# A change to a kernel

A Trainium2 kernel in Tile for eight cores. Each change is traced through the code before it is run; then its result is given, and at the end why.

## The inputs

From the reference program:

~~~python
kernel_name = 'mk_prb_d1_jaxref_r2_9d93a5'
~~~

The reference program's inputs, by name, type and shape, before any split over the cores:

~~~text
L0_attn_x: bfloat16 [2, 4096, 512]
L0_attn_A_ssm: bfloat16 [512, 16]
L0_attn_B_ssm: bfloat16 [512, 16]
L0_attn_C_ssm: bfloat16 [512, 16]
L0_attn_D_ssm: bfloat16 [512]
L0_attn_scale1: bfloat16 [512]
L0_attn_scale2: bfloat16 [512]
L0_attn_w1: bfloat16 [512, 2048]
L0_attn_b1: bfloat16 [2048]
L0_attn_w2: bfloat16 [2048, 512]
L0_attn_b2: bfloat16 [512]
L0_ffn_w_gate: bfloat16 [1408, 512]
L0_ffn_w_up: bfloat16 [1408, 512]
L0_ffn_w_down: bfloat16 [512, 1408]
~~~

## The kernel

This version passes the check below.

~~~python
import ml_dtypes
import numpy as np
import concourse.bass as bass
from concourse import mybir
from concourse.libnrt import (
    PhysicalAddress,
    get_dma_mask_from_physical,
    logical_to_physical_core_id,
)
BF = mybir.dt.bfloat16
F32 = mybir.dt.float32
U16 = mybir.dt.uint16
ALU = mybir.AluOpType
AF = mybir.ActivationFunctionType
AX = mybir.AxisListType.X
ET = mybir.EngineType
ALL = [list(range(8))]
def input_shard_spec():
    all8 = ("core_a", "core_b", "hbm")
    return {
        "L0_attn_x": ("core_a", ("core_b", "hbm"), None),
        "L0_attn_A_ssm": (all8, None),
        "L0_attn_B_ssm": (all8, None),
        "L0_attn_C_ssm": (all8, None),
        "L0_attn_D_ssm": (all8,),
        "L0_attn_scale1": (all8,),
        "L0_ffn_w_gate": ("core_a", ("core_b", "hbm")),
        "L0_ffn_w_up": ("core_a", ("core_b", "hbm")),
        "L0_ffn_w_down": (all8, None),
    }
def _consts():
    eye = np.eye(128, dtype=np.float32)
    mats = np.zeros((128, 128 + 128 + 8 + 512), np.float32)
    mats[:, 0:128] = eye
    mats[:, 128:256] = eye[::-1]
    for p in range(128):
        mats[p, 256 + p // 16] = 1.0
        for m in range(8):
            mats[p, 264 + m * 64:264 + (m + 1) * 64] = 1.0 if m == p // 16 else 0.0
    f = np.zeros((128, 20 + 128 + 129 + 128), np.float32)
    f[:, 0] = -np.arange(128)
    f[:, 2:4] = -1.0 / 512
    f[:, 4:6] = 1.0 / 512
    f[:, 6:8] = 1e-5
    f[:, 8:10] = 1e-6
    f[:, 10:14] = -0.5
    f[:, 14] = -1.0
    f[:, 15] = 1.0
    dt = np.exp(np.linspace(np.log(0.001), np.log(0.1), 16)).astype(np.float32)
    f[:, 20:148] = np.tile(dt, 8)[None]
    f[:, 148:277] = -np.arange(129, dtype=np.float32)[None]
    f[:, 277:405] = eye
    return mats.astype(ml_dtypes.bfloat16), f
def kernel(tc, ins, outs):
    nc = tc.nc
    full = lambda t: t[tuple(slice(None) for _ in t.shape)]
    ins = {k: full(v) for k, v in ins.items()}
    outs = [full(o) for o in outs]
    V, S, G, PE = nc.vector, nc.scalar, nc.gpsimd, nc.tensor
    x_d = ins["L0_attn_x"][0]
    out = outs[0].rearrange("b s d -> (b s) d")
    mats_np, f_np = _consts()
    mats_d = nc.inline_tensor(mats_np)
    f_d = nc.inline_tensor(f_np)
    kr_d = nc.dram_tensor("kr_d", [256, 64], BF)
    PIECES = [(c, 0, 512) for c in range(7)] + [(7, 0, 256), (7, 256, 256)]
    lands = [nc.dram_tensor(f"land{i}", [8, 128, n], BF) for i, (_, _, n) in enumerate(PIECES)]
    from contextlib import ExitStack
    with ExitStack() as es:
        P = es.enter_context(tc.sbuf_pool(name="main", bufs=1))
        ps = es.enter_context(tc.psum_pool(name="ps", bufs=1))
        es.enter_context(tc.manual_schedule(engines={ET.PE, ET.DVE, ET.Activation, ET.Pool, ET.SP}))
        def psum(tag, shape, dt=F32):
            bufs = {"gu": 4, "tp": 2, "mm": 2}[tag]
            return ps.tile(shape, dt, tag=tag, name=tag, bufs=bufs)
        def T(shape, dt=BF, name=None, tag=None, bufs=1):
            return P.tile(shape, dt, name=name, tag=tag or name, bufs=bufs)
        TT, TS = V.tensor_tensor, V.tensor_scalar
        GT = G.tensor_tensor
        act = S.activation
        wraw = T([88, 2, 2, 4, 128], name="wraw", tag="w1")
        for a, k in enumerate(("w_gate", "w_up")):
            (nc.sync, nc.scalar)[a].dma_start(out=wraw[:, :, a], in_=ins[f"L0_ffn_{k}"].rearrange("(u p n) h -> p u n h", u=2, n=4))
        xs = T([128, 8, 512], name="xs")
        xv = x_d.rearrange("(c p) d -> p c d", p=128)
        cm = T([128, mats_np.shape[1]], name="cm")
        cf = T([128, f_np.shape[1]], F32, name="cf")
        nc.sync.dma_start(out=xs[:, 0:2], in_=xv[:, 0:2])
        nc.scalar.dma_start(out=cf[:], in_=f_d[:, :])
        nc.scalar.dma_start(out=cm[:], in_=mats_d[:, :])
        nc.sync.dma_start(out=xs[:, 2:4], in_=xv[:, 2:4])
        nc.sync.dma_start(out=xs[:, 4:8], in_=xv[:, 4:8])
        ident, flip, mask8 = cm[:, 0:128], cm[:, 128:256], cm[:, 256:264]
        maskx = cm[:, 264:776]
        negj = cf[:, 0:1]
        cneg, c512, ceps, ceps6, chalf = (cf[:, 2 * i:2 * i + 2] for i in range(1, 6))
        cm1, c1 = cf[:, 14:15], cf[:, 15:16]
        dtr = cf[:, 20:148]
        iota, idf = cf[:, 148:277], cf[:, 277:405]
        abc = T([8, 3, 128], name="abc")
        for i, k in enumerate("ABC"):
            G.dma_start(out=abc[:, i], in_=ins[f"L0_attn_{k}_ssm"].rearrange("(g m) n -> g (m n)", m=8))
        s1g = T([8, 8], name="s1g")
        G.dma_start(out=s1g[:], in_=ins["L0_attn_scale1"].rearrange("(g m) -> g m", m=8))
        ds = T([1, 2, 64], name="ds")
        G.dma_start(out=ds[:, 0], in_=ins["L0_attn_D_ssm"].unsqueeze(0))
        G.dma_start(out=ds[:, 1], in_=ins["L0_attn_scale1"].unsqueeze(0))
        wgu_t = T([128, 2, 8, 704], name="wgu", tag="wgu")
        wgu = [wgu_t[:, u] for u in range(2)]
        ur = T([128, 8, 512], name="ur", tag="ur")
        ucols = ur[:].rearrange("p r (c m) -> p m (r c)", m=64)
        yr = T([128, 8, 512], name="yr")
        x1v = lambda c: yr[:, :, c * 64:(c + 1) * 64]
        wd = T([128, 8, 704], name="wd")
        xnp = T([128, 8, 4, 16, 8], name="xnp")
        xqT = T([128, 4, 1024], name="xqT")
        us = T([128, 8, 8, 64], name="us", tag="us")
        vp = T([128, 8, 8, 128], name="vp", tag="big1")
        D0 = T([128, 8, 2, 32], F32, name="D0", tag="hT7")
        kr = T([128, 2, 64], name="kr")
        si = T([128, 8, 2, 32], name="si")
        def scales(amax, np_, n, tag, bufs=1):
            s = T([128, n], name=f"s_{tag}", bufs=bufs)
            r = T([128, n], name=f"r_{tag}", bufs=bufs)
            TS(s[0:np_], amax, 1.0 / 6.0, 1e-12, op0=ALU.mult, op1=ALU.max)
            yield
            with nc.allow_low_precision("block scale reciprocal"):
                V.reciprocal(r[0:np_], s[0:np_])
                yield
            return s, r
        def scales_to(s, r, amax):
            TS(s, amax, 1.0 / 6.0, 1e-12, op0=ALU.mult, op1=ALU.max)
            yield
            with nc.allow_low_precision("block scale reciprocal"):
                V.reciprocal(r, s)
                yield
        def round4(xr, m):
            TS(m.bitcast(U16), xr.bitcast(U16), 0x7FFF, None, op0=ALU.bitwise_and)
            yield
            TS(m, m, 64.0, 96.0, op0=ALU.mult, op1=ALU.max)
            yield
            TT(xr, xr, m, op=ALU.add)
            yield
            TT(xr, xr, m, op=ALU.subtract)
            yield
        def gather(i, dst, src):
            inc = cc.remote_dma_broadcast_einops(dst, src, remote_sem=cc.sems[i], repeat="R p f -> S p R f")
            cc.wait_inc(cc.sems[i], inc, acquire=[dst])
        def exchange(i, dst, src):
            inc = cc.remote_dma_broadcast_einops(dst, src, remote_sem=cc.sems[i], rearrange="R p S f -> S p R f")
            cc.wait_inc(cc.sems[i], inc, acquire=[dst])
        def run(*gens):
            live, vals = list(enumerate(gens)), [None] * len(gens)
            while live:
                nxt = []
                for i, g in live:
                    try:
                        next(g)
                        nxt.append((i, g))
                    except StopIteration as e:
                        vals[i] = e.value
                live = nxt
            return vals[0] if len(vals) == 1 else vals
        def w_quant(u, eng):
            raw = wraw[:, u].rearrange("p a n (b j) -> p (a n b) j", j=16)
            wam = T([88, 64], F32, name="wam", bufs=2)
            V.tensor_reduce(wam[:], raw, axis=AX, op=ALU.max, apply_absolute_value=True)
            yield
            s, r = yield from scales(wam[:], 88, 64, "w", 2)
            wx = T([88, 1024], name="wx", tag="sc0", bufs=2)
            wm = T([88, 1024], name="wm", tag="sc1", bufs=2)
            wq = T([88, 1024], name="wq", tag="sc2", bufs=2)
            TT(wx[:].rearrange("p (b j) -> p b j", j=16), raw, r[0:88].unsqueeze(2).broadcast_to([88, 64, 16]), op=ALU.mult)
            yield
            yield from round4(wx[:], wm[:])
            eng.tensor_tensor(wq[:].rearrange("p (c j b) -> p c b j", b=8, j=16), wx[:].rearrange("p (c b j) -> p c b j", b=8, j=16), s[0:88].rearrange("p (c b) -> p c b", b=8).unsqueeze(3).broadcast_to([88, 8, 8, 16]), op=ALU.mult)
            yield
            return wq
        def w_send(u, wq, xr=None):
            wT = T([128, 2, 16, 22], name="wT", tag=("hT3", "hT2")[u])
            tp = psum("tp", [128, 2, 4, 88], BF)
            for a in range(2):
                for n in range(4):
                    PE.transpose(tp[:, a, n], wq[:, (a * 4 + n) * 128:(a * 4 + n + 1) * 128], ident[0:88, 0:88])
            if xr:
                x_tr(xr)
            for a in range(2):
                S.copy(wT[:, a].rearrange("p (pp n) b -> p n pp b", n=4), tp[:, a].rearrange("p n (b pp) -> p n pp b", pp=4))
            gather(u, wgu[u], wT[:].rearrange("p a j b -> p (a j b)"))
        nm = T([128, 8], F32, name="nm")
        vs = T([128, 8], F32, name="vs")
        rstd = T([128, 8], F32, name="rstd")
        kk = T([128, 8], F32, name="kk")
        nb = T([128, 8], F32, name="nb")
        def ln_sum(g):
            for c in (2 * g, 2 * g + 1):
                junk = T([128, 512], name="junk", bufs=1)
                act(junk[:], xs[:, c], AF.Identity, scale=-1.0 / 512, accum_out=nm[:, c:c + 1])
        def ln_sq(g):
            for c in (2 * g, 2 * g + 1):
                junk = T([128, 512], name="junk", bufs=1)
                act(junk[:], xs[:, c], AF.Square, bias=nm[:, c:c + 1], accum_out=vs[:, c:c + 1])
            q = slice(2 * g, 2 * g + 2)
            GT(vs[:, q], vs[:, q], c512, op=ALU.mult)
            GT(rstd[:, q], vs[:, q], ceps, op=ALU.add)
            GT(rstd[:, q], rstd[:, q], chalf, op=ALU.pow)
            GT(nb[:, q], nm[:, q], rstd[:, q], op=ALU.mult)
        fks = {}
        def ln_k(g):
            q = slice(2 * g, 2 * g + 2)
            GT(kk[:, q], rstd[:, q], rstd[:, q], op=ALU.mult)
            GT(kk[:, q], kk[:, q], vs[:, q], op=ALU.mult)
            GT(kk[:, q], kk[:, q], ceps6, op=ALU.add)
            GT(kk[:, q], kk[:, q], chalf, op=ALU.pow)
            for c in (2 * g, 2 * g + 1):
                fks[c] = T([128, 128], name="fk", bufs=4)
                GT(fks[c][:], flip, kk[:, c:c + 1].broadcast_to([128, 128]), op=ALU.mult)
        def ln_xn(g):
            for c in (2 * g, 2 * g + 1):
                act(xnp[:, c], xs[:, c].rearrange("p (k b j) -> p k j b", b=8, j=16), AF.Identity, bias=nb[:, c:c + 1], scale=rstd[:, c:c + 1])
        xn_nat = lambda c: xnp[:, c].rearrange("p k j b -> p k b j")
        def flips(g):
            for c in (2 * g, 2 * g + 1):
                fp = psum("mm", [128, 512])
                PE.matmul(fp[:], fks[c][:], xnp[:, c].rearrange("p k j b -> p (k j b)"), start=True, stop=True)
                S.copy(us[:, :, c, :].rearrange("p (k s) (b j) -> p k s b j", s=2, j=16), fp[:].rearrange("p (k j s b) -> p k s b j", k=4, j=16, s=2))
        def x_quant(c, n):
            cs = slice(c, c + n)
            xam = T([128, 64], F32, name="xam", bufs=2)
            s, r = T([128, 64], name="s_x", bufs=2), T([128, 64], name="r_x", bufs=2)
            m = n * 32
            V.tensor_reduce(xam[:, 0:m].rearrange("p (k b) -> p k b", b=8), xnp[:, cs].rearrange("p c k j b -> p (c k) b j"), axis=AX, op=ALU.max, apply_absolute_value=True)
            yield
            yield from scales_to(s[:, 0:m], r[:, 0:m], xam[:, 0:m])
            xr = T([128, 1024], name="xr", tag="sc0", bufs=2)
            xm = T([128, 1024], name="xm", tag="sc1", bufs=2)
            e = n * 512
            xrv = xr[:, 0:e].rearrange("p (k j b) -> p k j b", j=16, b=8)
            bc = lambda t: t[:, 0:m].rearrange("p (k b) -> p k b", b=8).unsqueeze(2).broadcast_to([128, n * 4, 16, 8])
            TT(xrv, xnp[:, cs].rearrange("p c k j b -> p (c k) j b"), bc(r), op=ALU.mult)
            yield
            yield from round4(xr[:, 0:e], xm[:, 0:e])
            TT(xrv, xrv, bc(s), op=ALU.mult)
            yield
            return c, n, xr
        def x_tr(cnx):
            c, n, xr = cnx
            tp = psum("tp", [128, n, 4, 128], BF)
            for i in range(4 * n):
                PE.transpose(tp[:, i // 4, i % 4], xr[:, i * 128:(i + 1) * 128], ident)
            S.copy(xqT[:, :, c * 128:(c + n) * 128].rearrange("p k (c t) -> p c k t", c=n), tp[:])
        ea = T([8, 128], F32, name="ea", tag="o", bufs=2)
        ac = T([8, 2, 128], F32, name="ac")
        om = T([8, 128], F32, name="om")
        rea = T([8, 128], F32, name="rea", tag="o", bufs=2)
        arow = T([128, 2, 8], F32, name="arow")
        dA128 = T([128, 8], F32, name="dA128")
        mc = T([128, 8, 8], name="mc")
        dsum = T([1, 64], name="dsum")
        ek = T([128, 8, 130], name="ek", tag="hT5")
        toep = T([128, 128, 64], name="toep", tag="big0")
        def par_a():
            act(ea[:], abc[:, 0], AF.Exp)
            act(rea[:], abc[:, 0], AF.Exp, scale=-1.0)
            GT(ac[:, 0], ea[:], dtr[0:8], op=ALU.mult)
        def par_a2():
            act(om[:], ac[:, 0], AF.Exp, scale=-1.0)
            GT(rea[:], rea[:], abc[:, 1], op=ALU.mult)
            GT(rea[:], rea[:], abc[:, 2], op=ALU.mult)
            GT(rea[:].rearrange("g (m n) -> g m n", n=16), rea[:].rearrange("g (m n) -> g m n", n=16), s1g[:].unsqueeze(2).broadcast_to([8, 8, 16]), op=ALU.mult)
            GT(om[:], om[:], rea[:], op=ALU.mult)
            GT(ac[:, 1], rea[:], om[:], op=ALU.subtract)
            GT(dsum[:], ds[:, 0], ds[:, 1], op=ALU.mult)
        def par_b():
            arow_p = psum("mm", [128, 2, 8])
            for i in range(2):
                PE.transpose(arow_p[:, i], ac[:, i], idf[0:8, 0:8])
            S.copy(arow[:], arow_p[:])
            act(dA128[:], arow[:, 0], AF.Exp, scale=-128.0)
            prod = T([128, 8, 129], F32, name="prod", tag="big0")
            GT(prod[:], iota.unsqueeze(1).broadcast_to([128, 8, 129]), arow[:, 0].unsqueeze(2).broadcast_to([128, 8, 129]), op=ALU.mult)
            GT(mc[:], mask8.unsqueeze(1).broadcast_to([128, 8, 8]), arow[:, 1].unsqueeze(2).broadcast_to([128, 8, 8]), op=ALU.mult)
            return prod
        def par_e(prod):
            act(ek[:, :, 0:129], prod[:], AF.Exp)
        def par_k():
            kp = psum("mm", [128, 64])
            for g in range(8):
                PE.matmul(kp[:, 8 * g:8 * g + 8], ek[:, g, 0:128], mc[:, g], start=(g == 0), stop=False)
            PE.matmul(kp[:], ident[0:1, :], dsum[:], start=False, stop=True)
            S.copy(kr[:, 0], kp[:])
            S.dma_start(out=kr_d[127:255, :], in_=kr[:, 0])
        def par_t():
            S.dma_start(out=toep[:].rearrange("p i m -> p (i m)"), in_=bass.AP(kr_d[:, :].tensor, 0, [[64, 128], [1, 8192]]))
        def par_c():
            vt = psum("tp", [128, 8, 128], BF)
            for g in range(8):
                PE.transpose(vt[:, g], ek[:, g, 0:128], ident)
            vpa = vp[:]
            vdiag = bass.AP(vpa.tensor, vpa.offset, [list(vpa.ap[0]), [1024, 8], [144, 8], [1, 16]])
            S.copy(vdiag, vt[:].rearrange("p g (m n) -> p g m n", n=16))
            G.tensor_copy(D0[:, :, :, 1:32], dA128[:].unsqueeze(2).unsqueeze(3).broadcast_to([128, 8, 2, 31]))
        so = T([128, 512], F32, name="so", tag="hT6")
        sm = T([128, 8, 8, 64], name="sm", tag="big1")
        def states():
            zp = psum("mm", [128, 8, 64])
            for g in range(8):
                for m in range(8):
                    PE.matmul(zp[:, g], vp[:, g, m], ucols[:, 8 * g + m], start=(g == 0 and m == 0), stop=(g == 7 and m == 7))
            V.tensor_tensor_scan(so[:], D0[:].rearrange("p a b c -> p (a b c)"), zp[:].rearrange("p a b -> p (a b)"), 0.0, op0=ALU.mult, op1=ALU.add)
            sov = so[:].rearrange("p (g b c) -> p g b c", g=8, b=2)
            for b in range(2):
                TT(si[:, :, b, 1:32], sov[:, :, b, 0:31], arow[:, 1].unsqueeze(2).broadcast_to([128, 8, 31]), op=ALU.mult)
            for g in range(8):
                TT(sm[:, g], si[:, g].rearrange("p b c -> p (b c)").unsqueeze(1).broadcast_to([128, 8, 64]), maskx.rearrange("p (m c) -> p m c", m=8), op=ALU.mult)
        def apply(ys, gs):
            ysv = ys[:].rearrange("p s c m -> p m (s c)")
            for g in gs:
                yp = psum(("mm", "gu")[g % 2], [128, 8, 64])
                for m in range(8):
                    PE.matmul(yp[:, m], toep[:, :, 8 * g + m], ucols[:, 8 * g + m], start=(m == 0), stop=False)
                PE.matmul(yp[:].rearrange("p m c -> p (m c)"), ek[:, g, 1:129], sm[:, g].rearrange("p m c -> p (m c)"), start=False, stop=True)
                S.copy(ysv[:, 8 * g:8 * g + 8], yp[:])
        def wd_quant(h):
            if True:
                raw = wdraw[:, h * 704:(h + 1) * 704].rearrange("p (b j) -> p b j", j=16)
                dam = T([64, 44], F32, name="dam", bufs=2)
                V.tensor_reduce(dam[:], raw, axis=AX, op=ALU.max, apply_absolute_value=True)
                yield
                s, r = yield from scales(dam[:], 64, 44, "d", 2)
                dx = T([64, 704], name="dx", tag="sc0", bufs=2)
                dm = T([64, 704], name="dm", tag="sc1", bufs=2)
                dh = T([64, 704], name="dq", tag="sc2", bufs=2)
                TT(dx[:].rearrange("p (b j) -> p b j", j=16), raw, r[0:64].unsqueeze(2).broadcast_to([64, 44, 16]), op=ALU.mult)
                yield
                yield from round4(dx[:], dm[:])
                TT(dh[:].rearrange("p (h j b) -> p h b j", h=2, j=16), dx[:].rearrange("p (h b j) -> p h b j", h=2, j=16), s[0:64].rearrange("p (h b) -> p h b", h=2).unsqueeze(3).broadcast_to([64, 2, 22, 16]), op=ALU.mult)
                yield
                return dh
        def wd_send(dq):
            wdT = T([128, 11, 64], name="wdT", tag="hT1")
            tp = psum("tp", [128, 11, 64], BF)
            for i in range(11):
                if i == 5:
                    PE.transpose(tp[0:64, 5], dq[0][:, 640:704], ident[0:64, 0:64])
                    PE.transpose(tp[64:128, 5], dq[1][:, 0:64], ident[0:64, 0:64])
                elif i < 5:
                    PE.transpose(tp[:, i], dq[0][:, i * 128:(i + 1) * 128], ident[0:64, 0:64])
                else:
                    PE.transpose(tp[:, i], dq[1][:, i * 128 - 704:i * 128 - 576], ident[0:64, 0:64])
            S.copy(wdT[:], tp[:])
            gather(4, wd[:], wdT[:].rearrange("p a b -> p (a b)"))
        hs, hTs = {}, {}
        def gate_up(c, u, eng, *fill):
            if c not in hs:
                hs[c] = T([128, 1408], name="h", bufs=7)
            h = hs[c]
            for half in range(2):
                gp = psum("gu", [128, 352])
                up = psum("gu", [128, 352])
                for a, pt in enumerate((gp, up)):
                    for k in range(4):
                        PE.matmul(pt[:], xqT[:, k, c * 128:(c + 1) * 128], wgu[u][:, half * 4 + k, a * 352:(a + 1) * 352], start=(k == 0), stop=(k == 3))
                sg = T([128, 352], name="sg", bufs=5)
                act(sg[:], gp[:], AF.Silu)
                ub = T([128, 352], name="ub", bufs=5)
                S.copy(ub[:], up[:])
                qq = half * 2 + u
                eng.tensor_tensor(h[:, qq * 352:(qq + 1) * 352], sg[:], ub[:], op=ALU.mult)
                if half < len(fill):
                    fill[half]()
        def h_quant(c, eng=None):
            h = hs[c]
            hm = T([128, 1408], name="hm", tag="sc1", bufs=2)
            am = T([128, 88], F32, name="am", bufs=2)
            V.tensor_reduce(am[:], h[:].rearrange("p (q j b) -> p q b j", q=4, j=16), axis=AX, op=ALU.max, apply_absolute_value=True)
            yield
            s, r = yield from scales(am[:], 128, 88, "h", bufs=2)
            hv = h[:].rearrange("p (q j b) -> p q j b", q=4, j=16)
            bc = lambda t: t[:].rearrange("p (q b) -> p q b", q=4).unsqueeze(2).broadcast_to([128, 4, 16, 22])
            TT(hv, hv, bc(r), op=ALU.mult)
            yield
            yield from round4(h[:], hm[:])
            (eng or G).tensor_tensor(hv, hv, bc(s), op=ALU.mult)
            yield
        def h_tr(c):
            h = hs[c]
            hT = hTs[c] = T([128, 11, 128], name=f"hT{c}")
            for lo, n in ((0, 6), (6, 5)):
                tp = psum("tp", [128, n, 128], BF)
                for i in range(n):
                    PE.transpose(tp[:, i], h[:, (lo + i) * 128:(lo + i + 1) * 128], ident)
                S.copy(hT[:, lo:lo + n], tp[:])
        ss = T([128, 8], F32, name="ss")
        r2 = T([128, 8], F32, name="r2")
        def a_x1(hf):
            for c in range(4 * hf, 4 * hf + 4):
                yv = x1v(c).rearrange("p (k r) (b j) -> p k r b j", r=2, j=16)
                TT(yv, xnp[:, c].rearrange("p k j (r b) -> p k r b j", r=2), yv, op=ALU.add)
        def a_sq(c):
            junk = T([128, 512], name="junk")
            act(junk[:].rearrange("p (r m) -> p r m", r=8), x1v(c), AF.Square, accum_out=ss[:, c:c + 1])
        def a_r2(hf):
            sl = slice(4 * hf, 4 * hf + 4)
            GT(r2[:, sl], ss[:, sl], cf[:, 4:5].broadcast_to([128, 4]), op=ALU.mult)
            GT(r2[:, sl], r2[:, sl], cf[:, 8:9].broadcast_to([128, 4]), op=ALU.add)
            GT(r2[:, sl], r2[:, sl], cf[:, 10:14], op=ALU.pow)
        def a_h2(hf):
            h2s = []
            for c in range(4 * hf, 4 * hf + 4):
                h2 = T([128, 512], name="h2", tag=("sc0", "sc2")[c % 2], bufs=2)
                h2s.append(h2)
                TS(h2[:].rearrange("p (r m) -> p r m", r=8), x1v(c), r2[:, c:c + 1], None, op0=ALU.mult)
            return h2s
        def a_tr(hf, h2s, ks=range(4)):
            for k in ks:
                tp = psum("tp", [128, 4, 128], BF)
                for i in range(4):
                    PE.transpose(tp[:, i], h2s[i][:, k * 128:(k + 1) * 128], ident)
                act(h2T[:, k, hf * 512:(hf + 1) * 512], tp[:].rearrange("p i t -> p (i t)"), AF.Copy, scale=bs[:, 16 + k:17 + k])
        def a_res(c):
            rv = res[:, c].rearrange("p (r m) -> p r m", r=8)
            GT(res[:, c], xs[:, c], b2b[:], op=ALU.add)
            GT(rv, rv, x1v(c), op=ALU.add)
        gTs = {}
        def mm1(hf, fs):
            for f in fs:
                pt = psum("gu", [128, 512])
                for k in range(4):
                    PE.matmul(pt[:], w1[:, k, f * 128:(f + 1) * 128], h2T[:, k, hf * 512:(hf + 1) * 512], start=(k == 0), stop=(k == 3))
                act(gTs[hf][:, f], pt[:], AF.Gelu, bias=bs[:, f:f + 1])
        def outp(c, piece, lo, n):
            cs = slice(lo, lo + n)
            pt = psum("mm", [128, n])
            for f in range(16):
                PE.matmul(pt[:], gTs[c // 4][:, f, (c % 4) * 128:(c % 4 + 1) * 128], w2[:, f, cs], start=(f == 0), stop=False)
            for i in range(11):
                PE.matmul(pt[:], hTs[c][:, i], wd[:].rearrange("p r (i m) -> p i r m", m=64)[:, i, lo // 64:(lo + n) // 64], start=False, stop=(i == 10))
            o = T([128, n], name="o", bufs=2)
            TT(o[:], pt[:], res[:, c, cs], op=ALU.add)
            for arm in tc.SwitchCoreId([ET.Pool, ET.SP], n=128):
                rank = arm.logical % 8
                node = arm.node_id_4 & 1
                phys = lambda k: logical_to_physical_core_id(arm.logical - rank + k, node, trn_type="TRN2")
                if rank:
                    root = phys(0)
                    pa = PhysicalAddress.from_phys(root)
                    cc.remote_dma(lands[piece][rank, :, :], o[:], remote_sem=cc.sems[5 + piece], pid=pa.pnc, routing_id=pa.rid, dma_engine_mask=get_dma_mask_from_physical(arm.pa.phys, root))
                else:
                    if piece == 0:
                        cc.wait_entry_barrier(synchronizes=[l[:, :, :] for l in lands])
                    tot = sum(bin(get_dma_mask_from_physical(phys(k), arm.pa.phys)).count("1") for k in range(1, 8))
                    cc.wait_inc(cc.sems[5 + piece], tot, acquire=[lands[piece][:, :, :]])
                    nc.sync.dma_start(out=out[c * 128:(c + 1) * 128, cs], in_=o[:])
                    if n == 512:
                        ov = out.rearrange("(r c q p) d -> c q r (p d)", r=8, c=8, q=16)[c]
                        lv = lands[piece][1:8, :, :].rearrange("r (q p) d -> q r (p d)", q=16)
                    else:
                        ov = out[:, cs].rearrange("(r c p) d -> c p r d", r=8, c=8)[c]
                        lv = lands[piece][1:8, :, :].rearrange("r p d -> p r d")
                    nc.sync.dma_start(out=ov[:, 1:8], in_=lv)
        cc = es.enter_context(tc.collective(replica_groups=ALL, shared_outs=[wgu[0], wgu[1], ur[:], yr[:], wd[:], *[l[:, :, :] for l in lands]], sems=14))
        vpz = vp[:].rearrange("p a b c -> p (a b c)").bitcast(mybir.dt.uint32)
        def warm(n):
            for _ in range(n):
                pt = psum("mm", [128, 512])
                PE.matmul(pt[:], ident, xs[:, 0], start=True, stop=True)
        G.memset(kr[:, 1], 0.0)
        nc.sync.dma_start(out=kr_d[0:127, :], in_=kr[0:127, 1])
        wdraw = T([64, 1408], name="wdraw", tag="hT4")
        nc.sync.dma_start(out=wdraw[:], in_=ins["L0_ffn_w_down"])
        G.memset(D0[:], 0.0)
        G.memset(si[:], 0.0)
        ln_sum(0)
        ln_sq(0)
        par_a()
        ln_sum(1)
        wq0 = run(w_quant(0, V))
        ln_xn(0)
        par_a2()
        ln_sq(1)
        ln_k(0)
        w_send(0, wq0)
        prod = par_b()
        warm(7)
        ln_xn(1)
        ln_sum(2)
        flips(0)
        warm(9)
        wq1, xr = run(w_quant(1, V), x_quant(0, 1))
        par_e(prod)
        ln_sq(2)
        w_send(1, wq1, xr)
        ln_k(1)
        gate_up(0, 0, G)
        par_k()
        flips(1)
        ln_xn(2)
        xr, xr23 = run(x_quant(1, 1), x_quant(2, 2))
        x_tr(xr)
        ln_sum(3)
        G.memset(vpz, 0)
        ln_sq(3)
        gate_up(1, 0, G)
        ln_k(2)
        par_t()
        gate_up(0, 1, G)
        ln_xn(3)
        x_tr(xr23)
        gate_up(1, 1, G)
        ln_k(3)
        flips(2)
        gate_up(2, 0, G)
        flips(3)
        exchange(2, ur[:], us[:].rearrange("p s c m -> p s (c m)"))
        xr45 = run(x_quant(4, 2))
        xr67 = run(x_quant(6, 2))
        gate_up(2, 1, G)
        run(h_quant(0, G))
        par_c()
        gate_up(3, 0, G)
        dq0 = run(wd_quant(0))
        x_tr(xr45)
        gate_up(3, 1, G)
        vec20 = T([20, 128], name="vec20")
        S.dma_start(out=vec20[0:16, :], in_=ins["L0_attn_b1"].rearrange("(f p) -> f p", p=128))
        S.dma_start(out=vec20[16:20, :], in_=ins["L0_attn_scale2"].rearrange("(f p) -> f p", p=128))
        b2b = T([128, 512], name="b2b")
        S.dma_start(out=b2b[:], in_=ins["L0_attn_b2"].unsqueeze(0).broadcast_to([128, 512]))
        bs = T([128, 20], F32, name="bs")
        states()
        dq1 = run(wd_quant(1))
        gate_up(4, 0, G)
        h_tr(0)
        x_tr(xr67)
        w1 = T([128, 4, 2048], name="w1")
        S.dma_start(out=w1[:], in_=ins["L0_attn_w1"].rearrange("(k p) f -> p k f", p=128))
        gate_up(4, 1, G)
        ys = T([128, 8, 8, 64], name="ys", tag="us")
        apply(ys, range(8))
        exchange(3, yr[:], ys[:].rearrange("p s c m -> p s (c m)"))
        wd_send([dq0, dq1])
        vp20 = psum("tp", [128, 20], BF)
        PE.transpose(vp20[:], vec20[:], ident[0:20, 0:20])
        S.copy(bs[:], vp20[:])
        run(h_quant(1, G))
        gate_up(5, 0, G)
        gate_up(5, 1, G)
        a_x1(0)
        h2T = T([128, 4, 1024], name="h2T", tag="ur")
        res = xs
        gate_up(6, 0, G, lambda: a_sq(0), lambda: a_sq(1))
        a_x1(1)
        h_tr(1)
        gate_up(6, 1, G, lambda: a_sq(2), lambda: a_sq(3))
        a_r2(0)
        h2s = a_h2(0)
        gate_up(7, 0, G, lambda: a_sq(4), lambda: a_sq(5))
        a_tr(0, h2s)
        gate_up(7, 1, G, lambda: a_sq(6), lambda: a_sq(7))
        a_r2(1)
        run(h_quant(2, V))
        w2 = T([128, 16, 512], name="w2", tag="wgu")
        nc.sync.dma_start(out=w2[:], in_=ins["L0_attn_w2"].rearrange("(f p) d -> p f d", p=128))
        gTs[0] = T([128, 16, 512], name="gT0", tag="big0")
        gTs[1] = T([128, 16, 512], name="gT1", tag="big1")
        mm1(0, range(6))
        h_tr(2)
        run(h_quant(3))
        h2s = a_h2(1)
        a_res(0)
        mm1(0, range(6, 10))
        a_tr(1, h2s, (0, 1))
        mm1(0, range(10, 13))
        a_tr(1, h2s, (2, 3))
        mm1(0, range(13, 16))
        h_tr(3)
        run(h_quant(4))
        a_res(1)
        mm1(1, range(0, 6))
        h_tr(4)
        run(h_quant(5))
        a_res(2)
        mm1(1, range(6, 13))
        h_tr(5)
        run(h_quant(6))
        a_res(3)
        mm1(1, range(13, 16))
        run(h_quant(7))
        for i, p in enumerate(PIECES):
            if i == 0:
                for c in range(4, 8):
                    a_res(c)
            outp(p[0], i, p[1], p[2])
            if i < 2:
                h_tr(6 + i)
~~~

## The check

Each version is built for the chip and then run in the instruction-level simulator with its race detector on. The run must end, and the outputs must be finite and agree with the reference within bounds. A version can fail by a data race, a semaphore race, a deadlock, NaN or inf, wrong values, a read of memory that it has not written, or a refusal by the build. The simulator fills memory that was never written with NaN and refuses most reads of bytes that still belong to an earlier tile. Tile gives a tile its slot at its first write; tiles of one tag take their slots in the order in which the code first writes them, while other ready work may be reordered; a deadlock over slots is found when the kernel is built.

## Change 1, to the kernel above

~~~diff
--- before.py
+++ after.py
@@ -486,28 +486,28 @@
         ln_xn(1)
         ln_sum(2)
         flips(0)
-        warm(9)
+        warm(6)
         wq1, xr = run(w_quant(1, V), x_quant(0, 1))
         par_e(prod)
         ln_sq(2)
         w_send(1, wq1, xr)
         ln_k(1)
-        gate_up(0, 0, G)
+        xr1 = run(x_quant(1, 1))
+        xr23 = run(x_quant(2, 2))
+        gate_up(0, 0, G, lambda: x_tr(xr1))
+        ln_xn(2)
+        G.memset(vpz, 0)
+        gate_up(1, 0, G)
         par_k()
         flips(1)
-        ln_xn(2)
-        xr, xr23 = run(x_quant(1, 1), x_quant(2, 2))
-        x_tr(xr)
         ln_sum(3)
-        G.memset(vpz, 0)
+        ln_k(2)
+        x_tr(xr23)
+        gate_up(0, 1, G)
         ln_sq(3)
-        gate_up(1, 0, G)
-        ln_k(2)
         par_t()
-        gate_up(0, 1, G)
+        gate_up(1, 1, G)
         ln_xn(3)
-        x_tr(xr23)
-        gate_up(1, 1, G)
         ln_k(3)
         flips(2)
         gate_up(2, 0, G)
~~~

### Trace

1. Hunks, in the diff's order.
   - `warm(9)` becomes `warm(6)`: three fewer "mm" PSUM tiles and matmuls.
   - `x_quant(1, 1)` and `x_quant(2, 2)` move ahead of `gate_up(0, 0, G)`, each in its own `run`: tags sc0, sc1, xam, s_x, r_x.
   - `x_tr(xr1)` becomes a fill of `gate_up(0, 0)`: tag "tp", `xqT` columns 128:256.
   - `ln_xn(2)`, `G.memset(vpz, 0)` and `gate_up(1, 0, G)` move ahead of `par_k()` and `flips(1)`: `xnp`, "big1", "gu", "h".
   - `ln_k(2)` and `x_tr(xr23)` move up; `ln_sq(3)` and `par_t()` land after `gate_up(0, 1)`; `ln_xn(3)` now follows `gate_up(1, 1)`.

2. Warm tiles. "mm" has two slots, and the first writes run arow_p, 7 warm, 2 flips, now 6 warm, kp, 2 flips. Three fewer tiles can change the slot of later ones. Does kp depend on its bank's history? Its first matmul has `start=(g == 0)`, and the Trainium skill's PSUM page says such a matmul clears the bits of the whole 2 KiB bank over the quadrants it writes. The other seven groups write disjoint columns, then the `dsum` matmul adds to all. zp starts once at g=0, m=0; yp starts at m=0; the flips start themselves. No warm tile is read. The slot decides no value.

3. Quantiser inputs. `x_quant(2, 2)` reads `xnp[:, 2:4]`. Who writes it? `ln_xn(1)` covers c=2,3 and stands before `flips(0)`. `x_quant(1, 1)` reads c=1, from `ln_xn(0)`. Both are written before the moved reads. `run` with one generator returns `vals[0]`, the tuple (c, n, xr) that `x_tr` unpacks; `xr23` is (2, 2, tile), using m=64 and e=1024, the full tile widths.

4. sc0 slots, bufs=2: wx0→0, wx1→1, xr0→0, xr1→1, xr23→0, xr45→1, xr67→0. xr1 waits only for wx1's last reader, the final multiply of `w_quant(1, V)`, earlier on VectorE. xr23 waits for PE to transpose xr0: can PE reach that? It is `x_tr(xr)` inside `w_send(1, wq1, xr)`, whose inputs wq1 and xr0 came from the preceding `run`. PE is not behind x_quant(2, 2) there, so no cycle. xr45 needs `x_tr(xr1)`, now in the fill; xr67 needs `x_tr(xr23)`, before `gate_up(0, 1)`. Both precede `xr45 = run(...)`. Later, dx in `wd_quant(0)` waits for `x_tr(xr45)`, written after it, but the gate_up calls before both need ScalarE and GpSimd, not that dx; par_c and `h_quant(0, G)` also precede dx. That order is unaltered.

5. s_x, r_x and xam, two slots each, are VectorE-only here; sc1 likewise. First-write order x0, x1, x23 holds.

6. The fill. `if half < len(fill)` runs it after half 0 only. "tp" has two slots: w_send(1)'s tile and xr0's tile. Their copies are both on ScalarE inside w_send(1), ahead of any gate_up(0, 0) activation. PE waits for VectorE's xr1, whose chain needs nothing from gate_up(0, 0). `x_tr` writes `xqT[:, :, 128:256]`; half 1 of gate_up(0, 0) reads 0:128. Disjoint.

7. gate_up reads. `gate_up(1, 0)` needs chunk 1 of xqT: the fill's copy precedes it. Chunk 2 for `gate_up(2, 0)` comes from `x_tr(xr23)`, also before. `wgu[0]` and `wgu[1]` come from the gathers in w_send(0) and w_send(1), both earlier. The gate_up order (0,0), (1,0), (0,1), (1,1), (2,0) is unchanged, so "h", sg and ub rotate as before.

8. Layer-norm order. `ln_xn(2)` and `ln_k(2)` need rstd, nb and vs columns 4:6; `ln_sq(2)` ran before w_send(1). `ln_sq(3)` follows `ln_sum(3)`, and `ln_xn(3)` and `ln_k(3)` follow `ln_sq(3)`. fk has four slots: `ln_k(2)` reuses those of c=0,1, freed by `flips(0)`; `ln_k(3)` reuses c=2,3, freed by `flips(1)`, which still comes earlier. `flips(2)` finds fks[4], fks[5] and xnp 4,5 ready.

9. vp and toep. Is vp zeroed before use? `G.memset(vpz, 0)` precedes `par_c`'s diagonal copy; sm, sharing "big1", is written in `states()` after vp's last matmul. toep takes prod's "big0" slot: prod's last reader is `par_e`, earlier. `par_t` reads kr_d rows 0 to 254 (127·64+8191 = 16319); its writers, the zero DMA and par_k's store, both precede it in code. The queue does not order a DMA's read behind an earlier DMA's write, so the DRAM dependency needs a tracked wait; `S.dma_start(out=kr_d[127:255, :], ...)` and the read name the same tensor, and the move removes no wait.

10. Exchange. `us` is filled by flips(0) to flips(3), all before `exchange(2, ...)`. The remote sends keep their code order on every core.

11. Weighed: the riskiest new access is xr23's write into xr0's slot, closed by `w_send(1, wq1, xr)` issuing the xr0 transposes beforehand. Next is `gate_up(1, 0)` reading xqT chunk 1, closed by the fill. No fault is found; the forecast is that the version passes.

Verdict before the run: it passes the check (chance of passing: 92 in 100).

### Result

The version passed the check.

## Why change 1 passed

A near version read memory that it had not written, or went out of bounds:

~~~text
concourse.bass_interp.WorkerFailure: Worker process crashed during simulation: 1 (exit code 1), 2 (exit code 1), 3 (exit code 1), 4 (exit code 1), 5 (exit code 1), 6 (exit code 1), 7 (exit code 1), 8 (exit code 1)
Worker 1 raised RuntimeError: Attempt to read data for sbuf tensor nm_135 (id: 24) accessed memory that's uninitialized
(The other workers' errors are in this exception's `raised`, and on stderr.)
~~~

From that version to this one:

~~~diff
--- before.py
+++ after.py
@@ -498,5 +498,4 @@
         ln_xn(2)
         G.memset(vpz, 0)
-        ln_sq(3)
         gate_up(1, 0, G)
         par_k()
@@ -504,9 +503,10 @@
         ln_sum(3)
         ln_k(2)
+        x_tr(xr23)
+        gate_up(0, 1, G)
+        ln_sq(3)
         par_t()
-        gate_up(0, 1, G)
+        gate_up(1, 1, G)
         ln_xn(3)
-        x_tr(xr23)
-        gate_up(1, 1, G)
         ln_k(3)
         flips(2)
~~~

The move that the near version got wrong is in the layer-norm statistics for chunks 6 and 7. `ln_sum(3)` writes `nm[:, c:c + 1]` through `accum_out`, and `ln_sq(3)` reads the same columns as `bias=nm[:, c:c + 1]`. It then writes `rstd` and `nb`, which `ln_xn(3)` reads, and `vs`, which `ln_k(3)` reads. The change splits the old pair `ln_sum(3)`, `ln_sq(3)` but keeps this order. `ln_sum(3)` stands after `flips(1)`, `ln_sq(3)` after `gate_up(0, 1, G)`, and `ln_xn(3)` after `gate_up(1, 1, G)`.

The near version placed `ln_sq(3)` before `gate_up(1, 0, G)`, ahead of `ln_sum(3)`. `nm` columns 6 and 7 then had no writer, and the message says that `nm_135` was read uninitialized. The message names the tile, not the instruction. The Square bias is the first such read: no other call before `ln_sum(3)` reads unwritten `nm` columns, and the other reader in `ln_sq(3)`, the `nb` multiply, needs `rstd`, which is computed from that Square's `accum_out`.

The deciding rule is the check's own: memory never written is refused when an activation reads it as its bias. A dependency can hold a read only behind a write that the code has already issued. The near version also had `x_tr(xr23)` later, `gate_up(0, 1, G)` after `par_t()` and `ln_xn(3)` before `gate_up(1, 1, G)`; none of these calls touches `nm`.

On a chip. No chip run of this version is shown, and a pass in the simulator leaves that open.

The trace in hindsight. The forecast was right. Step 8 decided it, with "`ln_sq(3)` follows `ln_sum(3)`", the order that the near version broke. The sc0 slots, the fk reuse and kr_d's last index 16319 (row 254) recount correctly. Step 11 ranked the xr23 slot reuse as riskiest and did not mention `nm`. Step 9 leaves the order of the kr_d DMAs to a tracked DRAM wait, a builder behaviour that the printed lines do not show; the pass settles it in the simulator only.

To carry over. When a change splits or moves calls that fill and then use columns of one statistics tile, check for each group index that the writing call still comes before the reading call in the code.
